# A change to a kernel

A Trainium2 kernel in raw Bass. Each change is traced through the code before it is run; then its result is given, and at the end why.

## The inputs

From the reference program:

~~~python
kernel_name = 'mk_recurrent_d1_jaxref_r4_a2ee0a'
_drawn_inputs = setup_inputs
def setup_inputs(seed: int=0):
    np.random.seed(seed)
    _w = jnp.asarray
    def _L0_attn_setup():
        import math
        import jax, jax.numpy as jnp
        import numpy as np
        B, T, E = (2, 512, 1024)
        H, HKV = (32, 8)
        DH = E // H
        G = H // HKV
        ROPE_THETA = 500000.0
        ROPE_FACTOR = 32.0
        HI_FREQ_FACTOR = 4.0
        LO_FREQ_FACTOR = 1.0
        ORIG_CTX = 2048
        def _rope_cos_sin(t_len):
            inv_freq = 1.0 / ROPE_THETA ** (jnp.arange(0, DH, 2, dtype=jnp.float32) / DH)
            wavelen = 2.0 * math.pi / inv_freq
            cut_lo = ORIG_CTX / HI_FREQ_FACTOR
            cut_hi = ORIG_CTX / LO_FREQ_FACTOR
            inv_freq = jnp.where(wavelen > cut_hi, inv_freq / ROPE_FACTOR, inv_freq)
            smooth = (ORIG_CTX / wavelen - LO_FREQ_FACTOR) / (HI_FREQ_FACTOR - LO_FREQ_FACTOR)
            smoothed = (1.0 - smooth) * inv_freq / ROPE_FACTOR + smooth * inv_freq
            is_medium = ~(wavelen < cut_hi) & ~(wavelen > cut_lo)
            inv_freq = jnp.where(is_medium, smoothed, inv_freq)
            pos = jnp.arange(t_len, dtype=jnp.float32)
            freqs = pos[:, None] * inv_freq[None, :]
            emb = jnp.concatenate([freqs, freqs], axis=-1)
            return (jnp.cos(emb), jnp.sin(emb))
        def _rotate_half(x):
            x1, x2 = jnp.split(x, 2, axis=-1)
            return jnp.concatenate([-x2, x1], axis=-1)
        key = jax.random.key(seed)
        kx, kq, kk, kv, ko = jax.random.split(key, 5)
        w = lambda k, shape: jax.random.normal(k, shape, jnp.float32) * 0.02
        return {'x': jax.random.normal(kx, (B, T, E), jnp.float32), 'Wq': w(kq, (E, E)), 'Wk': w(kk, (HKV * DH, E)), 'Wv': w(kv, (HKV * DH, E)), 'Wo': w(ko, (E, E))}
    _L0_attn_in = _L0_attn_setup()
    def _L0_ffn_setup():
        import jax, jax.numpy as jnp
        import numpy as np
        B, S, K, N = (4, 512, 1024, 1024)
        key = jax.random.key(seed)
        k1, k2, k3, k4 = jax.random.split(key, 4)
        x = jax.random.normal(k1, (B, S, K), dtype=jnp.float32)
        qw = jax.random.randint(k2, (N, K), -128, 128, dtype=jnp.int32)
        sw = jax.random.uniform(k3, (), dtype=jnp.float32) * 0.02 + 0.001
        bias = jax.random.normal(k4, (N,), dtype=jnp.float32)
        return {'x': x, 'qw': qw, 'sw': sw, 'bias': bias}
    _L0_ffn_in = _L0_ffn_setup()
    _d = {'L0_attn_x': _L0_attn_in['x'], 'L0_attn_Wq': _L0_attn_in['Wq'], 'L0_attn_Wk': _L0_attn_in['Wk'], 'L0_attn_Wv': _L0_attn_in['Wv'], 'L0_attn_Wo': _L0_attn_in['Wo'], 'L0_ffn_qw': _L0_ffn_in['qw'], 'L0_ffn_sw': _L0_ffn_in['sw'], 'L0_ffn_bias': _L0_ffn_in['bias']}
    _x0 = _d['L0_attn_x']
    _d['L0_attn_x'] = jax.random.normal(jax.random.fold_in(jax.random.key(seed), 1), (2, 2048, 1024), dtype=_x0.dtype)
    del _x0
    return _d
def setup_inputs(seed=0):
    import zlib
    import numpy as np
    out = dict(_drawn_inputs(seed))
    spreads = {}
    factors = {'L0_ffn_bias': 3.946}
    for name, (base, spread) in spreads.items():
        noise = np.random.default_rng([zlib.crc32(name.encode()), seed]).standard_normal(out[name].shape)
        drawn = base * np.exp(spread * noise) if base else spread * noise
        out[name] = jnp.asarray(drawn.astype(out[name].dtype))
    for name, factor in factors.items():
        out[name] = (out[name] * factor).astype(out[name].dtype)
    return out
~~~

## The kernel

This version passes the check below. Parts that the changes do not touch are left out, as marked.

~~~python
from contextlib import ExitStack
import numpy as np
import concourse.bass as bass
from concourse import mybir
F32 = mybir.dt.float32
F16 = mybir.dt.float16
BF16 = mybir.dt.bfloat16
I32 = mybir.dt.int32
ALU = mybir.AluOpType
ACT = mybir.ActivationFunctionType
AX = mybir.AxisListType
P = 128
B, T, E = 2, 2048, 1024
H, HKV, DH = 32, 8, 32
G = H // HKV
KC = E // P
TB = 512
NTOK = B * T
NBLK = NTOK // TB
NQB = T // TB
TT = TB // P
NQKV = E + 2 * HKV * DH
QT = E // P
KT = HKV * DH // P
QK = QT + KT
# ... lines 26 to 49 left out
class Ring:
    def __init__(self, slots, n):
        self.slots, self.n = slots, n
    def slot(self, k):
        return k % self.n % self.slots
    def back(self, k):
        k %= self.n
        d = 1
        while (k - d) % self.n % self.slots != k % self.slots:
            d += 1
        return d
def build_constants(nc, c):
    ready = c["sem"]("constants_ready")
    with nc.Block() as block:
        @block.gpsimd
        def _(pool):
            n = 0
            for t in (c["ident16"], c["identb"], c["mask_qk"], c["mask_kq"]):
# ... lines 68 to 70 left out
            for t in (c["ident16"], c["identb"]):
# ... lines 72 to 79 left out
def prepare_weights(nc, c, tag, matrices, unit, inv):
    tiles = [(m, r) for m, (w, _, _, _) in enumerate(matrices) for r in range(w.shape[0] // P)]
    first = {}
    for n, (m, r) in enumerate(tiles):
        first.setdefault(m, n)
    NM, NT = len(matrices), len(tiles)
    with ExitStack() as stack:
        sb = lambda name, shape, dt: stack.enter_context(nc.sbuf_tensor(f"{name}_{tag}", shape, dt))
        sem = lambda name: stack.enter_context(nc.semaphore(f"{name}_{tag}"))
        raw = sb("raw", [P, NT, E], F32)
        high = sb("high", [P, 2, E], F16)
        rest = sb("rest", [P, 2, E], F16)
# ... lines 92 to 95 left out
        turned = [stack.enter_context(nc.psum_tensor(f"turned{i}_{tag}", [P, KC, P], F16)) for i in range(4)]
        loaded = [sem(f"loaded{m}") for m in range(NM)]
        chain, mmax_ready, gmax_ready, unit_ready = sem("chain"), sem("mmax_ready"), sem("gmax_ready"), sem("unit_ready")
        high_ready, rest_ready, turned_ready = sem("high_ready"), sem("rest_ready"), sem("turned_ready")
        high_out, rest_out = sem("high_out"), sem("rest_out")
        block = stack.enter_context(nc.Block())
        @block.sync
        def _(sp):
            for m, (w, _, _, _) in enumerate(matrices):
                k = w.shape[0] // P
                dst = raw[:, first[m]:first[m] + k, :]
                if w.dtype == I32:
                    dst = dst.bitcast(I32)
                sp.dma_start(dst, w.rearrange("(r p) k -> p r k", p=P)).then_inc(loaded[m], 16)
# ... lines 110 to 114 left out
        def _(dve):
            def evacuate(n):
                m, r = tiles[n]
                dst, col = matrices[m][2], matrices[m][3] + r * P
                dve.wait_ge(turned_ready, n + 1)
                nc.vector.tensor_copy(dst[:, 1, :, col:col + P],
                                      turned[2 * (n % 2) + 1][:, :, :]).then_inc(rest_out, 1)
            done = [0]
            def link(ins):
                done[0] += 1
                ins.then_inc(chain, 1)
                dve.wait_ge(chain, done[0])
            for n, (m, r) in enumerate(tiles):
# ... lines 128 to 133 left out
            for m in range(NM):
                k = matrices[m][0].shape[0] // P
                ins = nc.vector.reduce_max(mmax[:, m:m + 1], amax[:, first[m]:first[m] + k], AX.X)
                if m < NM - 1:
                    link(ins)
            ins.then_inc(mmax_ready, 1)
# ... lines 140 to 146 left out
            for n, (m, r) in enumerate(tiles):
# ... lines 148 to 157 left out
        def _(act):
            act.wait_ge(unit_ready, 1)
            for n in range(NT + 1):
# ... lines 161 to 167 left out
                if n >= 1:
                    m, r = tiles[n - 1]
                    dst, col = matrices[m][2], matrices[m][3] + r * P
                    act.wait_ge(turned_ready, n)
                    nc.scalar.activation(dst[:, 0, :, col:col + P], turned[2 * ((n - 1) % 2)][:, :, :],
                                         ACT.Copy).then_inc(high_out, 1)
        @block.tensor
        def _(pe):
            for n in range(NT):
                pe.wait_ge(high_ready, n + 1)
                pe.wait_ge(rest_ready, n + 1)
                if n >= 2:
                    pe.wait_ge(high_out, n - 1)
                    pe.wait_ge(rest_out, n - 1)
                for half, src in enumerate((high, rest)):
                    for k in range(KC):
# ... lines 184 to 194 stand in the diff
QS, VS, ZS = 4, 2, 4
def phase_a(nc, c, x, tables, q_dram, k_dram, v_dram, g_dram):
    wt, wf = c["w_qkv"], c["w_gate"]
    with ExitStack() as stack:
        sb = lambda name, shape, dt: stack.enter_context(nc.sbuf_tensor(name, shape, dt))
        sem = lambda name: stack.enter_context(nc.semaphore(name))
        xin = sb("xin", [P, TT, E], F32)
        xn = sb("xn", [P, E], F32)
        xhigh = sb("xhigh", [P, E], F16)
        xrest = sb("xrest", [P, E], F16)
        xt = sb("xt", [P, 2, 2, KC, TB], F16)
        stats = sb("stats", [P, 2, 6], F32)
        mv = sb("mv", [P, 2], F32)
        rstd = sb("rstd", [P, 1], F32)
        newton = sb("newton", [P, 1], F32)
        guess = sb("guess", [P, 1], I32)
# ... lines 211 to 214 left out
        pair = sb("pair", [P, QS, 2, TB], F16)
        vout = sb("vout", [P, VS, HKV * DH], F32)
        z = sb("z", [P, ZS, TB], F32)
        gout = sb("gout", [P, ZS, TB], F32)
        acc = [stack.enter_context(nc.psum_tensor(f"acc{i}", [P, TB], F32)) for i in range(ACC)]
        tp = [stack.enter_context(nc.psum_tensor(f"tp{i}", [P, KC, P], F16)) for i in range(2)]
        x_in = [sem(f"x_in{t}") for t in range(TT)]
        cs_in = [sem(f"cs_in{u}") for u in range(2)]
        a_chain = sem("a_chain")
        ln_done, high_done, rest_done, turn_done = sem("ln_done"), sem("high_done"), sem("rest_done"), sem("turn_done")
        high_out, rest_out = sem("high_out"), sem("rest_out")
        group_done, acc_out = sem("group_done"), sem("acc_out")
        pair_done = sem("pair_done")
        bias_done, gate_done = sem("bias_done"), sem("gate_done")
        pair_stored = [sem(f"pair_stored{s}") for s in range(QS)]
        v_stored = [sem(f"v_stored{s}") for s in range(VS)]
        g_stored = [sem(f"g_stored{s}") for s in range(ZS)]
        block = stack.enter_context(nc.Block())
        group = {s: n for n, s in enumerate([s for s in A_STEPS if s[0] in ("qk", "v", "gate")])}
        def over_blocks(eng, body):
            with eng.Fori(0, NBLK // 2 - 1) as i:
                body(i, 0, False)
                body(i, 1, False)
            body(NBLK // 2 - 1, 0, False)
            body(NBLK // 2 - 1, 1, True)
        def steps(last):
            return [s for s in A_STEPS if not (last and s[0] in ("ln", "split", "turn"))]
        passed = sem("passed_a")
        @block.sync
        def _(sp):
# ... lines 245 to 253 left out
            def body(i, u, last):
                nb = 2 * i + u
                if not last:
# ... lines 257 to 260 left out
                    sp.wait_ge(pair_done, nb * QK + 1)
                    sp.sem_inc(passed, 1)
                    load_tables(nb + 1, 1 - u)
                for s in steps(last):
                    kind, k = s
                    if kind == "qk":
                        n = u * QK + k
                        slot = n % QS
                        sp.wait_ge(pair_done, nb * QK + k + 2)
                        sp.sem_inc(passed, 1)
                        if k < QT:
                            dst = q_dram[k, :, :, bass.ds(nb * TB, TB)]
                        else:
                            dst = k_dram[k - QT, :, :, bass.ds(nb * TB, TB)]
                        sp.dma_start(dst, pair[:, slot, :, :]).then_inc(pair_stored[slot], 16)
# ... lines 276 to 281 left out
                    if kind == "gate":
# ... lines 283 to 286 left out
            over_blocks(sp, body)
            for s in range(QS):
                sp.wait_ge(pair_stored[s], 16 * (NBLK * QK // QS + 1))
# ... lines 290 to 294 left out
        def _(pool):
            def body(i, u, last):
                nb = 2 * i + u
                for k in range(2 * TT):
                    pool.wait_ge(acc_out, nb * GROUPS + group["gate", k] + 1 + ACC)
                    half = c["bias"][:, (k % 2) * TB:(k % 2 + 1) * TB]
                    nc.gpsimd.tensor_tensor(z[:, k % ZS, :], z[:, k % ZS, :], half, ALU.add).then_inc(bias_done, 1)
            over_blocks(pool, body)
        @block.vector
        def _(dve):
            swap = [(d + DH // 2) % DH for d in range(DH)]
            class Chain:
                base, n = 0, 0
                def link(self, ins):
                    self.n += 1
                    ins.then_inc(a_chain, 1)
# ... lines 311 to 313 left out
            def ln_step(nb, t):
# ... lines 315 to 323 left out
                for step in range(NEWTON):
# ... lines 325 to 340 left out
            def qk_step(i, u, k):
# ... lines 342 to 344 left out
                dve.wait_ge(acc_out, nb * GROUPS + group["qk", k] + 1 + ACC)
                src = qraw[:, k % 2, :]
                n = u * QK + k
                slot = n % QS
# ... lines 349 to 351 left out
                ins = nc.vector.tensor_tensor(qraw[:, k % 2, :], qcos[:, :], rot[:, :], ALU.add)
                ch.link(ins)
                dve.wait_ge(pair_stored[slot], 16 * (i * (2 * QK // QS) + n // QS + 1))
                ch.link(nc.vector.tensor_copy(pair[:, slot, 0, :], src))
                nc.vector.tensor_tensor(pair[:, slot, 1, :], src, pair[:, slot, 0, :],
                                        ALU.subtract).then_inc(pair_done, 1)
            LN_LINKS, QK_LINKS = 5 + 3 * NEWTON, 4
            for kind, t in A_FIRST:
                if kind == "ln":
                    ln_step(0, t)
                if kind == "split":
                    split_step(0, t)
                if kind == "turn":
                    turn_step(0, 0, t)
            FIRST_LINKS = ch.n
            BLOCK_LINKS = TT * LN_LINKS + QK * QK_LINKS
            def body(i, u, last):
                nb = 2 * i + u
                ch.base, ch.n = FIRST_LINKS + nb * BLOCK_LINKS, 0
                for kind, k in steps(last):
                    if kind == "ln":
                        ln_step(nb + 1, k)
                    if kind == "split":
                        split_step(nb + 1, k)
                    if kind == "turn":
                        turn_step(nb + 1, 1 - u, k)
                    if kind == "qk":
                        qk_step(i, u, k)
                assert last or ch.n == BLOCK_LINKS
            over_blocks(dve, body)
        @block.scalar
        def _(act):
# ... lines 384 to 393 left out
            for kind, t in A_FIRST:
                if kind == "ln":
                    ln_step(0, t)
                if kind == "turn":
                    turn_step(0, 0, t)
            def body(i, u, last):
# ... lines 400 to 404 left out
                for kind, k in steps(last):
                    if kind == "ln":
                        ln_step(nb + 1, k)
                    if kind == "turn":
                        turn_step(nb + 1, 1 - u, k)
                    if kind not in ("qk", "v", "gate"):
                        continue
                    g = group[kind, k]
                    bank = (u * GROUPS + g) % ACC
                    if kind == "gate":
                        act.wait_ge(gate_done, nb * 2 * TT + max(k - ZS + 2, 1))
                    act.wait_ge(group_done, nb * GROUPS + g + 1)
                    if kind == "qk":
                        act.wait_ge(pair_done, nb * QK + max(k, 1))
                        nc.scalar.activation(qraw[:, k % 2, :], acc[bank][:, :], ACT.Copy,
                                             scale=Q_DOWN).then_inc(acc_out, 1)
                    if kind == "v":
                        act.wait_ge(v_stored[k % VS], 16 * (nb * (TT // VS) + k // VS + 1))
                        nc.scalar.activation(vout[:, k % VS, :], acc[bank][:, 0:HKV * DH], ACT.Copy,
                                             scale=V_DOWN).then_inc(acc_out, 1)
                    if kind == "gate":
                        nc.scalar.activation(z[:, k % ZS, :], acc[bank][:, :], ACT.Copy,
# ... lines 427 to 431 left out
            over_blocks(act, body)
        @block.tensor
        def _(pe):
            def turn_step(nb, u, t):
# ... lines 436 to 439 left out
                for half, src in enumerate((xhigh, xrest)):
                    for k in range(KC):
                        last = nc.tensor.transpose(tp[half][:, k, :], src[:, k * P:(k + 1) * P], c["ident16"][:, :])
                last.then_inc(turn_done, 1)
            for kind, t in A_FIRST:
                if kind == "turn":
                    turn_step(0, 0, t)
            def products(out, pairs):
                order = [(a, b, k) for k in range(KC) for a, b in ((0, 0), (0, 1), (1, 0))]
                for n, (a, b, k) in enumerate(order):
                    lhsT, rhs = pairs(a, b, k)
                    last = nc.tensor.matmul(out, lhsT, rhs, start=(n == 0), stop=(n == len(order) - 1))
                last.then_inc(group_done, 1)
            def body(i, u, last):
# ... lines 454 to 456 left out
                for kind, k in steps(last):
                    if kind == "turn":
                        turn_step(nb + 1, 1 - u, k)
                    if kind not in ("qk", "v", "gate"):
                        continue
                    g = group[kind, k]
                    out = acc[(u * GROUPS + g) % ACC]
                    pe.wait_ge(acc_out, nb * GROUPS + g + 1)
                    if kind == "qk":
                        products(out[:, :], lambda a, b, j: (wt[:, a, j, k * P:(k + 1) * P], xt[:, u, b, j, :]))
                    if kind == "v":
                        products(out[:, 0:HKV * DH],
                                 lambda a, b, j: (xt[:, u, a, j, k * P:(k + 1) * P], wt[:, b, j, QK * P:NQKV]))
                    if kind == "gate":
                        t, half = k // 2, k % 2
# ... lines 472 to 524 stand in the diff
        sb = lambda name, shape, dt: stack.enter_context(nc.sbuf_tensor(name, shape, dt))
        sem = lambda name: stack.enter_context(nc.semaphore(name))
        ps = lambda name, shape, dt: stack.enter_context(nc.psum_tensor(name, shape, dt))
        qs = [sb(f"qs{u}", [P, G, T], F16) for u in range(NU)]
        ks = [sb(f"ks{u}", [P, T], F16) for u in range(NU)]
        vs = [sb(f"vs{u}", [P, NKT, DH], F32) for u in range(NU)]
        prob = sb("prob", [P, P_GEN, G, TB], F32)
        psum = sb("psum", [P, SUMS, G, TB], F32)
        mpart = sb("mpart", [P, G * TT, NQB], F32)
        mfull = sb("mfull", [P, G * TT], F32)
        mpair = sb("mpair", [P, G * TT, DH], F16)
        rden = sb("rden", [P, TB], F32)
        cval = sb("cval", [P, TB], F32)
        cpair = sb("cpair", [P, 2, 2, TB], F16)
        p_max = [ps(f"p_max{i}", [P, TB], F32) for i in range(S1_BANKS)]
# ... lines 540 to 557 stand in the diff
                    body(g, u, {kind: eng.snap((g * NU + u) * N[kind]) for kind in kinds}, False)
# ... lines 559 to 586 stand in the diff
                tok = slice(u * T, (u + 1) * T)
                for part, row in ((0, 0), (0, DH), (1, 2 * DH)):
                    sp.dma_start(qs[u][row:row + DH, :, :],
                                 q_dram[g, :, part, tok].rearrange("(h d) t -> d h t", h=G)).then_inc(group_in[u], 16)
                for part, row in ((0, 0), (1, DH), (0, 2 * DH)):
                    sp.dma_start(ks[u][row:row + DH, :], k_dram[g, :, part, tok]).then_inc(group_in[u], 16)
                sp.dma_start(vs[u][:, :, :], v_dram[g, :, u * NKT:(u + 1) * NKT, :]).then_inc(group_in[u], 16)
            for s in range(2):
                sp.sem_inc(ctx_stored[s], 16)
            for u in range(NU):
                load(0, u)
            def body(g, u, before, last):
                for qb in range(NQB):
                    sp.wait_ge(ctx_ready, before["norm"] + (qb + 1))
                    sp.sem_inc(passed, 1)
                    sp.dma_start(ctx_dram[g, :, :, u * T + qb * TB:u * T + (qb + 1) * TB],
# ... lines 603 to 605 left out
            over_groups(sp, ["norm"], body)
            for s in range(2):
                sp.wait_ge(ctx_stored[s], 16 * (HKV * NU * NQB // 2 + 1))
        @block.gpsimd
        def _(pool):
            nc.gpsimd.memset(mpair[:, :, :], 0.0).then_inc(init_done, 1)
            def body(g, u, before, last):
                k = 0
                for s in sched:
                    if s[0] != "sum" or not s[3]:
                        continue
                    _, qb, kt, _ = s
                    step = sum(TT * (q + 1) for q in range(qb)) + kt
                    for h in range(G):
                        pool.wait_ge(exp_done, before["score"] + (G * (step + 1) + h + 1 + S2_BANKS))
                        if h == 0:
                            pool.wait_ge(sums_done, before["sum"] + (sum_before(k) + 1))
                        nc.gpsimd.tensor_tensor(psum[:, k % SUMS, h, :], prob[:, step % P_GEN, h, :],
                                                prob[:, (step + 1) % P_GEN, h, :], ALU.add).then_inc(pair_added, 1)
                    k += 1
            def sum_before(k):
                if k < SUMS:
                    return 0
                return items["sum"].index(pairs[k - SUMS]) + 1
            over_groups(pool, ["score", "sum"], body)
        @block.scalar
        def _(act):
            act.sem_inc(exp_done, S2_BANKS)
            def body(g, u, before, last):
                for n, (_, qb, kt, h) in enumerate(items["score"]):
                    off = P * max(kt - TT * qb, 0)
# ... lines 637 to 653 stand in the diff
            def link(ins):
                chain["n"] += 1
                ins.then_inc(b_chain, 1)
                dve.wait_ge(b_chain, chain["base"] + chain["n"])
            dve.sem_inc(max_taken, S1_BANKS)
            dve.sem_inc(norm_done, 1)
            for u in range(NU):
                nc.vector.memset(ks[u][3 * DH:P, :], M_UNIT).then_inc(init_done, 1)
# ... lines 662 to 693 stand in the diff
                    dve.wait_ge(values_done, before["values"] + (items["values"].index(("values", qb, TT * (qb + 1) - 1)) + 2))
                    dve.wait_ge(sums_done, before["sum"] + (max(i for i, x in enumerate(items["sum"]) if x[1] == qb) + 2))
                    link(nc.vector.reciprocal(rden[:, :], p_sum[:, :]))
                    ins = nc.vector.tensor_tensor(cval[:, :], p_val[:, :], rden[:, :], ALU.mult)
                    ins.then_inc(norm_done, 1)
                    dve.wait_ge(norm_done, before["norm"] + (qb + 2))
                    dve.wait_ge(ctx_stored[qb % 2], before["norm"] * 8 + 16 * (qb // 2 + 1))
                    link(nc.vector.tensor_copy(cpair[:, qb % 2, 0, :], cval[:, :]))
                    nc.vector.tensor_tensor(cpair[:, qb % 2, 1, :], cval[:, :], cpair[:, qb % 2, 0, :],
                                            ALU.subtract).then_inc(ctx_ready, 1)
            cnt = Count()
            for s in first:
                run(s, cnt, None, 0, False)
            first_links = chain["n"]
            LINKS = 3 * NQB + 2 * NQB
            def body(g, u, before, last):
                base = (g * NU + u) * LINKS + first_links
                chain["base"], chain["n"] = base if last or isinstance(g, int) else dve.snap(base), 0
                cnt = Count(before)
# ... lines 713 to 719 stand in the diff
            pe.sem_inc(sums_done, 1)
            pe.wait_ge(init_done, NU + 1)
# ... lines 722 to 735 stand in the diff
                                           ks[own][0:3 * DH, cb * TB:cb * TB + width], start=True, stop=not diagonal)
                    if diagonal:
# ... lines 738 to 762 stand in the diff
                        ins = nc.tensor.matmul(out[:, off:off + P], c["identb"][:, :], c["mask_kq"][:, :],
                                               start=False, stop=True)
                    ins.then_inc(scored, 1)
                if kind == "values":
                    _, qb, kt = s
                    off = P * max(kt - TT * qb, 0)
                    step = sum(TT * (q + 1) for q in range(qb)) + kt
                    if kt == 0:
                        pe.wait_ge(norm_done, before["norm"] + (qb + 1))
                    pe.wait_ge(exp_done, before["score"] + (G * (step + 1) + S2_BANKS))
                    for h in range(G):
                        ins = nc.tensor.matmul(p_val[h * DH:(h + 1) * DH, off:TB], vs[u][:, kt, :],
                                               prob[:, step % P_GEN, h, off:TB], start=(kt == 0),
                                               stop=(kt == TT * (qb + 1) - 1))
                    ins.then_inc(values_done, 1)
                if kind == "sum":
                    _, qb, kt, paired = s
                    off = P * max(kt - TT * qb, 0)
                    step = sum(TT * (q + 1) for q in range(qb)) + kt
                    mine = [x for x in items["sum"] if x[1] == qb]
                    if paired:
                        k = pairs.index(s)
                        pe.wait_ge(pair_added, before["pair"] * G + G * (k + 1))
                    for h in range(G):
                        src = psum[:, k % SUMS, h, :] if paired else prob[:, step % P_GEN, h, off:TB]
                        ins = nc.tensor.matmul(p_sum[h * DH:(h + 1) * DH, off:TB], c["ones"][:, :], src,
                                               start=(s == mine[0]), stop=(s == mine[-1]))
                    ins.then_inc(sums_done, 1)
            pe.wait_ge(group_in[0], 7 * 16)
            cnt = Count()
            for s in first:
# ... lines 794 to 802 stand in the diff
    wo = c["w_out"]
    HALVES = E // TB
    with ExitStack() as stack:
        sb = lambda name, shape, dt: stack.enter_context(nc.sbuf_tensor(name, shape, dt))
        sem = lambda name: stack.enter_context(nc.semaphore(name))
        cx = sb("cx", [P, 2, 2, HKV, TB], F16)
        xin = sb("x_again", [P, TT, E], F32)
        gin = sb("gin", [P, TT, E], F32)
        res = sb("res", [P, TT, E], F32)
        acc = [stack.enter_context(nc.psum_tensor(f"out_acc{i}", [P, TB], F32)) for i in range(ACC)]
        cx_in = [sem(f"cx_in{u}") for u in range(2)]
        xg_in = [sem(f"xg_in{t}") for t in range(TT)]
        stored = [sem(f"out_stored{t}") for t in range(TT)]
        group_done, gated, res_done = sem("c_group_done"), sem("gated"), sem("res_done")
        passed = sem("passed_c")
        block = stack.enter_context(nc.Block())
        PER = TT * HALVES
        def over_blocks(eng, body):
            with eng.Fori(0, NBLK // 2) as i:
                body(2 * i, i, 0)
                body(2 * i + 1, i, 1)
        @block.sync
        def _(sp):
            def body(nb, i, u):
# ... lines 827 to 832 left out
                for t in range(TT):
                    sp.wait_ge(res_done, nb * TT + t + 1)
                    sp.sem_inc(passed, 1)
                    rows = bass.ds(nb * TB + t * P, P)
                    sp.dma_start(xin[:, t, :], x[rows, :]).then_inc(xg_in[t], 16)
                    sp.dma_start(gin[:, t, :], g_dram[rows, :]).then_inc(xg_in[t], 16)
            over_blocks(sp, body)
        @block.tensor
        def _(pe):
            pe.sem_inc(group_done, PER + 1)
            def body(nb, i, u):
                pe.wait_ge(cx_in[u], 32 * (i + 1))
                for t in range(TT):
                    for half in range(HALVES):
                        n = t * HALVES + half
                        bank = acc[n % ACC]
                        pe.wait_ge(gated, nb * PER + n + 1)
                        order = [(a, b, g) for g in range(HKV) for a, b in ((0, 0), (0, 1), (1, 0))]
                        for m, (a, b, g) in enumerate(order):
                            ins = nc.tensor.matmul(bank[:, :], cx[:, u, a, g, t * P:(t + 1) * P],
                                                   wo[:, b, g, half * TB:(half + 1) * TB],
                                                   start=(m == 0), stop=(m == len(order) - 1))
                        ins.then_inc(group_done, 1)
            over_blocks(pe, body)
        @block.vector
        def _(dve):
            dve.sem_inc(gated, ACC)
            dve.sem_inc(res_done, TT)
            def body(nb, i, u):
# ... lines 862 to 873 left out
            over_blocks(dve, body)
        @block.scalar
        def _(act):
            for t in range(TT):
                act.sem_inc(stored[t], 16)
            def body(nb, i, u):
# ... lines 880 to 882 left out
            over_blocks(act, body)
            for t in range(TT):
                act.wait_ge(stored[t], 16 * NBLK + 16)
def program(nc, x, wq, wk, wv, wo, qw, sw, bias, tables, out):
    q_dram = nc.dram_tensor("q_pairs", [QT, P, 2, NTOK], F16, kind="Internal").ap()
    k_dram = nc.dram_tensor("k_pairs", [HKV, DH, 2, NTOK], F16, kind="Internal").ap()
    v_dram = nc.dram_tensor("v_tiles", [HKV, P, NTOK // P, DH], F32, kind="Internal").ap()
    g_dram = nc.dram_tensor("gate", [NTOK, E], F32, kind="Internal").ap()
    ctx_dram = nc.dram_tensor("context_pairs", [HKV, P, 2, NTOK], F16, kind="Internal").ap()
    with ExitStack() as stack:
        sb = lambda name, shape, dt: stack.enter_context(nc.sbuf_tensor(name, shape, dt))
        sem = lambda name: stack.enter_context(nc.semaphore(name))
        c = {"sem": sem}
        c["ident16"] = sb("ident16", [P, P], F16)
# ... lines 897 to 899 left out
        c["ones"] = sb("ones", [P, DH], F32)
# ... lines 901 to 905 left out
        with ExitStack() as early:
            esb = lambda name, shape, dt: early.enter_context(nc.sbuf_tensor(name, shape, dt))
            c["w_qkv"] = esb("w_qkv", [P, 2, KC, NQKV], F16)
            c["w_gate"] = esb("w_gate", [P, 2, KC, E], F16)
            prepare_weights(nc, c, "w", [(wq, False, c["w_qkv"], 0), (wk, False, c["w_qkv"], E),
                                         (wv, False, c["w_qkv"], E + HKV * DH), (qw, True, c["w_gate"], 0)],
                            unit[:, 0:4], inv[:, 0:4])
            c["bias"] = esb("bias", [P, E], F32)
            small_in, scales = sem("small_in"), sem("scales")
            with nc.Block() as block:
# ... lines 916 to 920 left out
                def _(dve):
# ... lines 922 to 925 left out
                    nc.vector.scalar_tensor_tensor(out=c["exp_scale"][:, :], in0=inv[:, 0:1],
                                                   scalar=float(DH ** -0.5 / (X_UP * Q_DOWN) ** 2), in1=inv[:, 1:2],
# ... lines 928 to 943 left out
def kernel(**inputs):
# ... lines 945 to 948 left out
    def add(name, a):
        a = np.ascontiguousarray(a)
        arrays[f"in_{name}"] = a
        args.append(nc.dram_tensor(f"in_{name}", a.shape, mybir.dt.from_np(a.dtype), kind="ExternalInput").ap())
# ... lines 953 to 959 left out
    args.append(nc.dram_tensor("out", [NTOK, E], F32, kind="ExternalOutput").ap())
# ... lines 961 to 963 left out
~~~

## The check

Each version is built for the chip and then run in the instruction-level simulator with its race detector on. The run must end, and the outputs must be finite and agree with the reference within bounds. A version can fail by a data race, a semaphore race, a deadlock, NaN or inf, wrong values, a read of memory that it has not written, or a refusal by the build. The simulator fills memory that was never written with NaN and refuses most reads of bytes that still belong to an earlier tile. The race detector takes semaphore waits and drains, with what follows from them, as order. Queue order serves between TensorE's matmuls and transposes, except in the row-tile case below; on another engine it does not order a compute instruction's write after an earlier compute instruction's read, whatever the distance. It also counts as data races, when nothing orders them, two engines on one PSUM bank and 32-partition quadrant, reads included; two matmuls from different row tiles of one tiling mode into one bank and quadrant; and two Pool instructions in which different Q7 cores both read or both write the same 16 partitions, the cores being counted from each operand's start partition. A wait on an engine's compute instruction covers its earlier compute instructions. Most reads of SBUF or PSUM bytes last written under another tensor's name are refused, padding included.

## Change 1, to the kernel above

~~~diff
--- before.py
+++ after.py
@@ -184,11 +184,10 @@
                         last = nc.tensor.transpose(turned[2 * (n % 2) + half][:, k, :], src[:, n % 2, k * P:(k + 1) * P],
                                                    c["ident16"][:, :])
                 last.then_inc(turned_ready, 1)
-A_STEPS = [("qk", 0), ("ln", 0), ("qk", 1), ("split", 0), ("qk", 2), ("turn", 0),
-           ("ln", 1), ("qk", 3), ("split", 1), ("qk", 4), ("turn", 1),
-           ("ln", 2), ("qk", 5), ("split", 2), ("qk", 6), ("turn", 2),
-           ("ln", 3), ("qk", 7), ("split", 3), ("qk", 8), ("turn", 3), ("qk", 9)]
-A_STEPS += [("v", t) for t in range(TT)] + [("gate", s) for s in range(2 * TT)]
+A_GROUPS = [("qk", k) for k in range(QK)] + [("v", t) for t in range(TT)] + [("gate", k) for k in range(2 * TT)]
+GAP = len(A_GROUPS) // TT
+AROUND = {GAP * t + lag: (kind, t) for t in range(TT) for kind, lag in (("ln", 0), ("split", 1), ("turn", 4))}
+A_STEPS = [s for g, step in enumerate(A_GROUPS) for s in ((AROUND[g], step) if g in AROUND else (step,))]
 A_FIRST = [(kind, t) for t in range(TT) for kind in ("ln", "split", "turn")]
 GROUPS = QK + TT + 2 * TT
 ACC = 4
@@ -472,53 +471,77 @@
                         products(out[:, :], lambda a, b, j: (xt[:, u, a, j, t * P:(t + 1) * P],
                                                              wf[:, b, j, half * TB:(half + 1) * TB]))
             over_blocks(pe, body)
-S1_BANKS, S2_BANKS = 2, 3
+S1_BANKS, S2_BANKS = 3, 3
 P_GEN = 4
 SUMS = 2
 NKT = T // P
 def max_tiles(qb):
     return [(h, t, c) for c in range(qb + 1) for h in range(G) for t in range(TT)]
+AHEAD = (0, 1)
+ROWS_LAG = 6
+def maxima_of(qbs):
+    out, due = [], []
+    for qb in qbs:
+        for n, m in enumerate(max_tiles(qb)):
+            if n == ROWS_LAG:
+                out += due
+                due = []
+            out.append(("max", qb, *m))
+        out += due + [("shift", qb)]
+        due = [("rows", qb, 0), ("rows", qb, 1)]
+    return out, due
+def ahead_stream():
+    out, due = maxima_of(AHEAD)
+    return out + due
 def group_schedule():
-    out = []
-    for qb in range(NQB):
-        nxt = (qb + 1) % NQB
+    steps = [(qb, kt) for qb in range(NQB) for kt in range(TT * (qb + 1))]
+    late = [qb for qb in range(NQB) if qb not in AHEAD]
+    own, due = maxima_of(late)
+    nxt, nxt_due = maxima_of(AHEAD)
+    turn = steps.index((NQB - 1, 0)) - 1
+    def pieces(xs, parts):
+        total, runs, n = sum(x[0] == "max" for x in xs), [[] for _ in range(parts)], 0
+        for x in xs:
+            runs[min(n * parts // total, parts - 1)].append(x)
+            n += x[0] == "max"
+        return runs
+    SPOTS = 5
+    spots = pieces(own, SPOTS * turn)
+    spots += [due] + [[] for _ in range(SPOTS - 1)]
+    spots += pieces(nxt, SPOTS * (len(steps) - turn - 2)) + [nxt_due] + [[] for _ in range(SPOTS - 1)]
+    out, finishing = [], []
+    for step, (qb, kt) in enumerate(steps):
         full = TT * qb
-        nkt = full + TT
-        maxima = [("max", nxt, *m) for m in max_tiles(nxt)]
-        early = nkt - 1
-        sums = []
-        for kt in range(nkt):
-            mine = maxima[len(maxima) * kt // early:len(maxima) * (kt + 1) // early] if kt < early else []
-            quarter = [mine[len(mine) * j // G:len(mine) * (j + 1) // G] for j in range(G)]
-            for h in range(G):
-                out.append(("score", qb, kt, h))
-                out += quarter[h]
-                if h == 1:
-                    if kt > 0:
-                        out.append(("values", qb, kt - 1))
-                        if kt - 1 >= full:
-                            sums.append(("sum", qb, kt - 1, False))
-                    if kt >= 4 and kt % 2 == 0 and kt - 4 < full:
-                        sums.append(("sum", qb, kt - 4, True))
-                    out += sums
-                    sums = []
-                if h == 2 and kt == nkt - 1:
-                    out.append(("rows", nxt, 0))
-                if h == 3 and kt == nkt - 1:
-                    out.append(("rows", nxt, 1))
-            if kt == early - 1:
-                out.append(("shift", nxt))
-        out.append(("values", qb, nkt - 1))
-        done = {s[2] for s in out if s[0] == "sum" and s[1] == qb and s[3]}
-        out += [("sum", qb, k, True) for k in range(0, full, 2) if k not in done]
-        out.append(("sum", qb, nkt - 1, False))
-        out.append(("norm", qb))
-    return out
+        last = kt == full + TT - 1
+        m = iter(spots[SPOTS * step:SPOTS * (step + 1)])
+        out += next(m)
+        out.append(("score", qb, kt, 0))
+        out.append(("score", qb, kt, 1))
+        out += next(m)
+        if kt > 0:
+            out.append(("values", qb, kt - 1))
+        else:
+            out += finishing
+        out += next(m)
+        out.append(("score", qb, kt, 2))
+        out.append(("score", qb, kt, 3))
+        out += next(m)
+        if kt >= 4 and kt % 2 == 0 and kt - 4 < full:
+            out.append(("sum", qb, kt - 4, True))
+        if kt - 1 >= full:
+            out.append(("sum", qb, kt - 1, False))
+        out += next(m)
+        if last:
+            done = [s[2] for s in out if s[0] == "sum" and s[1] == qb and s[3]]
+            finishing = [("values", qb, kt)]
+            finishing += [("sum", qb, k, True) for k in range(0, full, 2) if k not in done]
+            finishing += [("sum", qb, kt, False), ("norm", qb)]
+    return out + finishing
 def phase_b(nc, c, q_dram, k_dram, v_dram, ctx_dram):
     sched = group_schedule()
     NU = B
-    items = {kind: [s for s in sched if s[0] == kind] for kind in
-             ("max", "shift", "rows", "score", "values", "sum", "norm")}
+    items = {kind: [s for s in sched if s[0] == kind] for kind in ("shift", "score", "values", "sum", "norm")}
+    items["bank"] = [s for s in sched if s[0] in ("max", "rows")]
     pairs = items["pair"] = [s for s in items["sum"] if s[3]]
     N = {kind: len(v) for kind, v in items.items()}
     with ExitStack() as stack:
@@ -540,18 +563,21 @@
         p_sc = [ps(f"p_sc{i}", [P, TB], F32) for i in range(S2_BANKS)]
         p_val = ps("p_val", [P, TB], F32)
         p_sum = ps("p_sum", [P, TB], F32)
-        p_row = ps("p_row", [P, G * TT // 2, P], F16)
         group_in = [sem(f"group_in{u}") for u in range(NU)]
         init_done = sem("init_done")
         max_scored, max_taken = sem("max_scored"), sem("max_taken")
-        shift_ready, rows_turned, rows_ready = sem("shift_ready"), sem("rows_turned"), sem("rows_ready")
+        shift_ready = sem("shift_ready")
         scored, exp_done = sem("scored"), sem("exp_done")
         values_done, pair_added, sums_done, norm_done = sem("values_done"), sem("pair_added"), sem("sums_done"), sem("norm_done")
         b_chain, ctx_ready, passed = sem("b_chain"), sem("ctx_ready"), sem("passed_b")
         ctx_stored = [sem(f"ctx_stored{s}") for s in range(2)]
         block = stack.enter_context(nc.Block())
         sc_ring = Ring(S2_BANKS, NU * N["score"])
-        mx_ring = Ring(S1_BANKS, NU * N["max"])
+        mx_ring = Ring(S1_BANKS, NU * N["bank"])
+        first = ahead_stream()
+        LEAD = {"bank": sum(s[0] in ("max", "rows") for s in first), "shift": len(AHEAD)}
+        def rows_view(bank):
+            return p_max[bank][3 * DH:P, :].bitcast(F16).rearrange("p (j q) -> p j q", q=P)
         def over_groups(eng, kinds, body):
             with eng.Fori(0, HKV - 1) as g:
                 for u in range(NU):
@@ -559,28 +585,24 @@
             for u in range(NU):
                 body(HKV - 1, u, {kind: ((HKV - 1) * NU + u) * N[kind] for kind in kinds}, u == NU - 1)
         def schedule(last):
-            return [s for s in sched if not (last and s[0] in ("max", "shift", "rows") and s[1] == 0)]
-        first = [("max", 0, *m) for m in max_tiles(0)] + [("shift", 0), ("rows", 0, 0), ("rows", 0, 1)]
-        def lead(kind):
-            return sum(1 for s in first if s[0] == kind)
+            return [s for s in sched if not (last and s[0] in ("max", "shift", "rows") and s[1] in AHEAD)]
         class Count:
             def __init__(self, before=None):
-                self.done = dict.fromkeys(N, 0)
+                self.bank = self.shift = 0
                 self.before = before
-            def next(self, kind):
-                k = self.done[kind]
-                self.done[kind] += 1
-                if self.before is None:
-                    return k, k
-                return self.before[kind] + (k + lead(kind)), k + lead(kind)
-            def so_far(self, kind):
-                n = self.done[kind]
-                return n if self.before is None else self.before[kind] + (n + lead(kind))
-        def shifts(cnt, r):
-            n = (cnt.done["rows"] + 1 - r % 2) // 2 if r == 0 else cnt.done["rows"] // 2
-            return n if cnt.before is None else cnt.before["shift"] + (n + lead("shift"))
+            def next_bank(self):
+                k = self.bank
+                self.bank += 1
+                return (k, k) if self.before is None else (self.before["bank"] + (k + LEAD["bank"]), k + LEAD["bank"])
+            def banks(self):
+                return self.bank if self.before is None else self.before["bank"] + (self.bank + LEAD["bank"])
+            def shifts(self):
+                return self.shift if self.before is None else self.before["shift"] + (self.shift + LEAD["shift"])
+        def rows_at(qb, r):
+            own = [s for s in first if s[0] in ("max", "rows")] + items["bank"]
+            return own.index(("rows", qb, r)) + 1
         def owner(s, u):
-            return 1 - u if s[1] == 0 and s[0] in ("max", "rows") else u
+            return 1 - u if s[1] in AHEAD else u
         @block.sync
         def _(sp):
             def load(g, u):
@@ -637,17 +659,21 @@
                     act.wait_ge(scored, before["score"] + (n + 1))
                     if h == 0:
                         step = n // G
-                        v_before, s_before = readers(step - P_GEN) if step >= P_GEN else (0, 0)
+                        v_before, s_before, p_before = readers(step - P_GEN) if step >= P_GEN else (0, 0, 0)
                         act.wait_ge(values_done, before["values"] + (v_before + 1))
-                        act.wait_ge(sums_done, before["sum"] + (s_before + 1))
+                        if p_before:
+                            act.wait_ge(pair_added, before["pair"] * G + G * p_before)
+                        else:
+                            act.wait_ge(sums_done, before["sum"] + (s_before + 1))
                     nc.scalar.activation(prob[:, n // G % P_GEN, h, off:TB], p_sc[sc_ring.slot(u * N["score"] + n)][:, off:TB],
                                          ACT.Exp, scale=c["exp_scale"][:, 0:1]).then_inc(exp_done, 1)
             def readers(step):
                 _, qb, kt, _ = items["score"][step * G]
                 v = items["values"].index(("values", qb, kt)) + 1
-                key = ("sum", qb, kt, False) if kt >= TT * qb else ("sum", qb, kt - kt % 2, True)
-                return v, items["sum"].index(key) + 1
-            over_groups(act, ["score", "values", "sum"], body)
+                if kt >= TT * qb:
+                    return v, items["sum"].index(("sum", qb, kt, False)) + 1, 0
+                return v, 0, pairs.index(("sum", qb, kt - kt % 2, True)) + 1
+            over_groups(act, ["score", "values", "sum", "pair"], body)
         @block.vector
         def _(dve):
             chain = {"base": 0, "n": 0}
@@ -662,32 +688,29 @@
             dve.wait_ge(init_done, NU + 1)
             def run(s, cnt, g, u, last):
                 kind = s[0]
+                if kind in ("max", "rows"):
+                    m, k = cnt.next_bank()
+                    bank = mx_ring.slot(k if g is None else u * N["bank"] + k)
+                    dve.wait_ge(max_scored, m + 1)
                 if kind == "max":
                     _, qb, h, t, cb = s
-                    m, k = cnt.next(kind)
                     width = TB if cb < qb else P * (t + 1)
-                    bank = mx_ring.slot(u * N["max"] + k if g is not None else k)
-                    dve.wait_ge(max_scored, m + 1)
                     nc.vector.reduce_max(mpart[:, h * TT + t, cb:cb + 1], p_max[bank][:, 0:width],
                                          AX.X).then_inc(max_taken, 1)
                 if kind == "shift":
                     qb = s[1]
-                    m, _ = cnt.next(kind)
-                    dve.wait_ge(max_taken, cnt.so_far("max") + S1_BANKS)
+                    dve.wait_ge(max_taken, cnt.banks() + S1_BANKS)
                     link(nc.vector.reduce_max(mfull[:, :], mpart[:, :, 0:qb + 1], AX.X))
                     link(nc.vector.tensor_scalar(mfull[:, :], mfull[:, :], -1.0 / M_UNIT, None, ALU.mult))
-                    dve.wait_ge(rows_turned, 2 * m)
                     link(nc.vector.tensor_copy(mpair[:, :, 0], mfull[:, :]))
                     nc.vector.tensor_tensor(mpair[:, :, 1], mfull[:, :], mpair[:, :, 0],
                                             ALU.subtract).then_inc(shift_ready, 1)
+                    cnt.shift += 1
                 if kind == "rows":
                     _, qb, r = s
-                    m, _ = cnt.next(kind)
-                    dve.wait_ge(rows_turned, m + 1)
-                    dst = qs[u if g is None else owner(s, u)][3 * DH:P, 2 * r:2 * r + 2, qb * TB:(qb + 1) * TB]
-                    nc.vector.tensor_copy(dst,
-                                          p_row[3 * DH:P, :, :].rearrange("p (h t) q -> p h (t q)", h=2)
-                                          ).then_inc(rows_ready, 1)
+                    dst = qs[0 if g is None else owner(s, u)][3 * DH:P, 2 * r:2 * r + 2, qb * TB:(qb + 1) * TB]
+                    nc.vector.tensor_copy(dst, rows_view(bank).rearrange("p (h t) q -> p h (t q)", h=2)
+                                          ).then_inc(max_taken, 1)
                 if kind == "norm":
                     qb = s[1]
                     before = cnt.before
@@ -713,7 +736,7 @@
                 for s in schedule(last):
                     run(s, cnt, g, u, last)
                 assert last or chain["n"] == LINKS
-            over_groups(dve, ["max", "shift", "rows", "values", "sum", "norm"], body)
+            over_groups(dve, ["bank", "shift", "values", "sum", "norm"], body)
         @block.tensor
         def _(pe):
             pe.sem_inc(values_done, 1)
@@ -722,14 +745,15 @@
             def run(s, cnt, g, u):
                 kind = s[0]
                 before = cnt.before
-                own = u if g is None else owner(s, u)
+                if kind in ("max", "rows"):
+                    own = 0 if g is None else owner(s, u)
+                    m, k = cnt.next_bank()
+                    k = k if g is None else u * N["bank"] + k
+                    out = p_max[mx_ring.slot(k)]
                 if kind == "max":
                     _, qb, h, t, cb = s
-                    m, k = cnt.next(kind)
                     diagonal = cb == qb
                     width = P * (t + 1) if diagonal else TB
-                    k = k if g is None else u * N["max"] + k
-                    out = p_max[mx_ring.slot(k)]
                     pe.wait_ge(max_taken, m + (1 + S1_BANKS - mx_ring.back(k)))
                     q0 = qb * TB + t * P
                     ins = nc.tensor.matmul(out[:, 0:width], qs[own][0:3 * DH, h, q0:q0 + P],
@@ -738,25 +762,26 @@
                         ins = nc.tensor.matmul(out[:, width - P:width], c["identb"][:, :], c["mask_qk"][:, :],
                                                start=False, stop=True)
                     ins.then_inc(max_scored, 1)
+                if kind == "shift":
+                    cnt.shift += 1
                 if kind == "rows":
                     _, qb, r = s
-                    m, _ = cnt.next(kind)
-                    pe.wait_ge(shift_ready, shifts(cnt, r))
-                    pe.wait_ge(rows_ready, m)
+                    pe.wait_ge(shift_ready, cnt.shifts())
+                    pe.wait_ge(max_taken, m + (1 + S1_BANKS - mx_ring.back(k)))
                     for j in range(G * TT // 2):
-                        ins = nc.tensor.transpose(p_row[3 * DH:P, j, :], mpair[:, r * (G * TT // 2) + j, :],
-                                                  c["ident16"][:, :])
-                    ins.then_inc(rows_turned, 1)
+                        ins = nc.tensor.transpose(rows_view(mx_ring.slot(k))[:, j, :],
+                                                  mpair[:, r * (G * TT // 2) + j, :], c["ident16"][:, :])
+                    ins.then_inc(max_scored, 1)
                 if kind == "score":
                     _, qb, kt, h = s
-                    m, k = cnt.next(kind)
-                    k = u * N["score"] + k
+                    n = items["score"].index(s)
+                    k = u * N["score"] + n
                     off = P * max(kt - TT * qb, 0)
                     diagonal = kt >= TT * qb
                     out = p_sc[sc_ring.slot(k)]
-                    pe.wait_ge(exp_done, m + (1 + S2_BANKS - sc_ring.back(k)))
+                    pe.wait_ge(exp_done, before["score"] + (n + 1 + S2_BANKS - sc_ring.back(k)))
                     if kt == 0:
-                        pe.wait_ge(rows_ready, before["rows"] + (2 * qb + 1 + h // 2))
+                        pe.wait_ge(max_taken, before["bank"] + (rows_at(qb, h // 2) + S1_BANKS))
                     ins = nc.tensor.matmul(out[:, off:TB], ks[u][:, kt * P:(kt + 1) * P],
                                            qs[u][:, h, qb * TB + off:(qb + 1) * TB], start=True, stop=not diagonal)
                     if diagonal:
@@ -794,9 +819,11 @@
                 run(s, cnt, None, 0)
             def body(g, u, before, last):
                 cnt = Count(before)
+                fetched = False
                 for s in schedule(last):
-                    if s[0] == "max" and s[1] == 0 and cnt.done["max"] == N["max"] - len(max_tiles(0)):
+                    if s[0] == "max" and s[1] in AHEAD and not fetched:
                         pe.wait_ge(group_in[1 - u], 7 * 16 * (g + 1 + u))
+                        fetched = True
                     run(s, cnt, g, u)
             over_groups(pe, list(N), body)
 def phase_c(nc, c, x, g_dram, ctx_dram, out):
~~~

### Trace

1. The hunks in order.
- `A_STEPS`: the ln/split/turn steps of phase A are spread over the 22 groups.
- `S1_BANKS` goes 2→3, `AHEAD=(0,1)` and `maxima_of` are new, and `group_schedule` is rewritten.
- `p_row`, `rows_turned` and `rows_ready` go. Rows share `p_max`, `max_scored` and `max_taken`, with a ring over `N["bank"]`.
- `Count` and `owner` are rewritten, and `rows_at` is new.
- ACT waits on `pair_added` for full tiles.
- DVE and PE get new max, shift, rows and score waits. PE waits on `group_in` once per body.

2. Phase A order. GAP = 22//4 = 5. AROUND holds ln at 0,5,10,15, split at 1,6,11,16 and turn at 4,9,14,19, each before its group. No keys collide. The order within each t is ln, split, turn, and turn t precedes ln t+1, as in `A_FIRST`. The group numbering stays qk 0–9, v 10–13, gate 14–21. `BLOCK_LINKS` depends on counts only, so the assertion holds.

3. Does the later turn break xt? Block nb reads `xt[:, u]`, while turns write `1-u`, last read by block nb-1. The transposes follow those matmuls on PE, and evacuation follows `turn_done`. Turn 3 now sits before gate 5, still inside the body, so block nb+1 starts with all turns issued. The waits at the head of PE's body and in ln/split/turn are left out. In v and gate regions ln, split and turn have no qk between them on DVE, which is how the unchanged prologue runs them.

4. Can ln 0 before qk 0 deadlock? SP must reach body nb to load x. It first finishes the stores of nb-1, which hang on DVE, ACT, Pool and PE work of nb-1. Its printed wait `pair_done, nb*QK+1` needs only block nb-1, because the first count is an initial credit. The x-load lines are unprinted. On printed lines every wait points backwards.

5. PSUM: 3 `p_max` + 3 `p_sc` + `p_val` + `p_sum` = 8 banks, which fits once `p_row` is gone.

6. Schedule by hand. There are 4+8+12+16 = 40 steps and `turn` = 23. `own` has 48+64 = 112 maxima in 115 spots.
- Shift 2 comes at n=48, spot 49 (step 9). Rows 2 come at n=54, spot 55 (step 11). Scores of qb 2 start at step 12.
- Shift 3 is clamped to spot 114 (step 22). Rows 3 open step 23, and qb 3 starts at 24.
- `nxt` has 48 maxima in 75 spots, steps 24–38. Rows 0 fall at n=22, spot 34 (step 30). Shift 1 is in step 38, and rows 1 in step 39.
- Spots total 115+5+75+5 = 200 = 5·40, so the five `next(m)` calls never run out.

7. Bank counts. `N["bank"]` = 160+8 = 168 and `LEAD["bank"]` = 48+4 = 52. The ring length 336 is a multiple of 3, so `back` is always 3. PE waits `max_taken ≥ m+1`; with 3 credits that means item m-3 was taken. DVE computes the same bank from `u * N["bank"] + k`. The first body begins at k=52 after the prologue's 0–51. A body runs 116 late items, then 52 ahead, so the ahead items land at global `before_next + 0..51`. The last body omits only the trailing ones.

8. `rows_at`. For qb 0, r 0 the index is 22, giving 23; the wait is before+23+3 with 3 credits. Qb 2 gives 52+54+1 = 107. Both are exact positions, and both rows copies precede the score in schedule order. h//2 selects the r whose copy wrote heads 2r and 2r+1. Every row 96–127 that a score reads is therefore written first.

9. Removed waits: `rows_turned, 2*m` guarded `mpair` against the transposes. DVE now runs both rows of one qb before the next shift, and each waits `max_scored` for its transposes. The order is shift2, rows2, shift3, rows3, shift0, rows0, shift1, rows1, so `mpair` is free each time. `rows_ready` guarded `p_row`; the ring wait replaces it. `mfull` and `mpart` reuse is covered by `max_taken, banks()+3` and the links.

10. Shift counts: prologue 1 and 2; body 1+2 = 3 for qb 2, 4 for qb 3, 5 for the next qb 0, with 4 per body. The next body's base agrees. Links: the prologue gives 6, and a body has 4·3+4·2 = 20 = `LINKS`.

11. Rows in a `p_max` bank: 32 partitions × 512 fp32 viewed as 1024 fp16 = 8×128. Each transpose has unit step and even length, so its pairs fill aligned words, and the output dtype matches the input's. It clears the bank's bits in quadrant 3; the Trainium skill's PSUM page says such a transpose overwrites whatever its flag. The next maximum uses `start=True`, so stale data is not added. The tensor name stays the same. Whether `bitcast` on this slice narrows as intended depends on the builder; nothing printed contradicts it.

12. Collisions on the shared banks: PE returns to a bank only after `max_taken` of its third predecessor, and rows copies now increment it. DVE reads only after `max_scored`. No third engine touches `p_max`.

13. Prob ring: step S overwrites step S-4. Full tiles have readers `values` and Pool's add; the paired sum reads `psum`. ACT waits `values_done` and G·p_before of `pair_added`, which covers all four heads of both tiles. Diagonal tiles keep `sums_done`. Steps 0–3 wait for all values and sums of earlier bodies.

14. Does that cycle? Pool's pair k waits for the sum of pair k-2. For qb 3, kt=4 (pair 0 of qb 3 due), pair k-2 belongs to qb 2, summed at its kt=8. Within a qb the sum of kt'=kt-4 is issued at step kt, before scores of step kt+4. No cycle. Every full pair is summed in its own qb (qb 1: kt 4,6; qb 2: 4–10; qb 3: 4–14).

15. `finishing` after scores 0 and 1 of the next qb: `values(kt=0)` comes one step later and waits `norm_done`, and the first sum of each qb follows that. So `p_val` and `p_sum` are not overwritten early. `mine[0]` is pair 0 (or diagonal tile 0 for qb 0) with off 0, and `mine[-1]` is the last diagonal. The final `finishing` closes the body.

16. Score ring: 320%3 = 2, so wrap distances are 2, 2 and 5; `back` finds them. PE's scores 0 and 1 wait on earlier exponentials.

17. Fetch: the first ahead maximum is at step 24. For u=0 `group_in[1] ≥ 112(g+1)`, for u=1 `group_in[0] ≥ 112(g+2)`. The other buffer's previous body ended before this one, so its reload (conditions unprinted) can proceed. DMA writes rows 0–95 and DVE writes 96–127. Old score reads precede the rows transposes on PE, which DVE has waited for.

18. Weighing: no fault survives. The riskiest access is the fp16 rows view inside `p_max`, closed by `pe.wait_ge(max_taken, m + (1 + S1_BANKS - mx_ring.back(k)))` and DVE's `max_scored, m + 1`. The remaining doubt lies in unprinted phase A waits and the narrowing bitcast. The forecast is a pass.

Verdict before the run: it passes the check (chance of passing: 83 in 100).

### Result

The version passed the check.

## Why change 1 passed

A near version deadlocked:

~~~text
DeadlockException: Deadlock detected!
simulate(): machine quiescent with 11 timeline(s) still parked — deadlock:
  Core 0: ACT waits for PE, PE waits for ACT.
  The program has branches, so an instruction said to be still to come may never run.
  Core 0: ACT is stuck at I-8663 (Activation, kernel.py:665): sums_done (Sem155) is 5 and must be >= 6. PE I-18182 (Matmult, kernel.py:809) adds 1 on each pass of its loop, and PE is stuck in that loop at I-18815; 111 more instructions would add to it.
[cut]
~~~

From that version to this one:

~~~diff
--- before.py
+++ after.py
@@ -660,7 +660,10 @@
                     if h == 0:
                         step = n // G
-                        v_before, s_before = readers(step - P_GEN) if step >= P_GEN else (0, 0)
+                        v_before, s_before, p_before = readers(step - P_GEN) if step >= P_GEN else (0, 0, 0)
                         act.wait_ge(values_done, before["values"] + (v_before + 1))
-                        act.wait_ge(sums_done, before["sum"] + (s_before + 1))
+                        if p_before:
+                            act.wait_ge(pair_added, before["pair"] * G + G * p_before)
+                        else:
+                            act.wait_ge(sums_done, before["sum"] + (s_before + 1))
                     nc.scalar.activation(prob[:, n // G % P_GEN, h, off:TB], p_sc[sc_ring.slot(u * N["score"] + n)][:, off:TB],
                                          ACT.Exp, scale=c["exp_scale"][:, 0:1]).then_inc(exp_done, 1)
@@ -668,7 +671,8 @@
                 _, qb, kt, _ = items["score"][step * G]
                 v = items["values"].index(("values", qb, kt)) + 1
-                key = ("sum", qb, kt, False) if kt >= TT * qb else ("sum", qb, kt - kt % 2, True)
-                return v, items["sum"].index(key) + 1
-            over_groups(act, ["score", "values", "sum"], body)
+                if kt >= TT * qb:
+                    return v, items["sum"].index(("sum", qb, kt, False)) + 1, 0
+                return v, 0, pairs.index(("sum", qb, kt - kt % 2, True)) + 1
+            over_groups(act, ["score", "values", "sum", "pair"], body)
         @block.vector
         def _(dve):
~~~

The weakest place is ACT's reuse wait on the four-step `prob` ring, measured against the new position of the sums. The new schedule emits `("sum", qb, kt - 4, True)` only after scores 2 and 3 of step kt.

In the near version, ACT at h == 0 of (qb 1, kt 4) waited for the sum of pair (1, 0). Qb 0 has four sums, so this is the fifth, which with one credit needs `sums_done` 6. The message shows 5, with PE and ACT waiting for each other.

The closing link is the three-bank `p_sc` ring. Inside a body, score 3 of a step needs the exponential of score 0 of that step. PE therefore likely stopped at score (1, 4, 3), ahead of the sum that ACT awaited; the message does not name PE's wait.

This version waits on `pair_added, before["pair"] * G + G * p_before`, here 4. Pool needs only the exponentials of kt 0 and 1 and an initial credit for that pair. Later, Pool needs the sum of pair k-2, which PE issues in an earlier step. The bytes stay protected because paired sums read `psum`, and the two readers of a full `prob` tile are covered by `values_done` and `pair_added`. The deciding rule, wait order against bank reuse, comes from the code.

The trace in hindsight. The outcome was forecast, with the main risk only partly closed. Step 13 found the deciding wait: "Full tiles have readers `values` and Pool's add; the paired sum reads `psum`." Step 14 tested Pool against PE and correctly placed the sum of kt-4 in step kt. Neither step set ACT's wait at score 0 against PE's score 3 in the same step, and step 16 checked only scores 0 and 1 at the wrap. The final step named the rows view as riskiest instead. Steps 3, 4 and 17 rest partly on left-out lines, and step 11 left the narrowing bitcast open. The pass settles those doubts for the build and the simulator only; a chip run is not run.

To carry over. When a schedule moves a buffer's consumer later, check that the producer's reuse wait does not depend on an instruction queued behind work that needs that same producer step. Waiting for the buffer's actual readers, as with `pair_added` here, can break that cycle.
